# A change to a kernel

A Trainium2 kernel in raw Bass. Each change is traced through the code before it is run; then its result is given, and at the end why.

## The inputs

From the reference program:

~~~python
kernel_name = 'mk_xattn_ffn_d1_seqx_r8_26cd4e'
~~~

The reference program's inputs, by name, type and shape:

~~~text
x: float32 [8, 128, 128]
ctx_1024: float32 [8, 77, 128]
L0_xattn_wq: float32 [128, 128]
L0_xattn_wk: float32 [128, 128]
L0_xattn_wv: float32 [128, 128]
L0_xattn_wproj: float32 [128, 128]
L0_ffn_gate_w: float32 [32, 128]
L0_ffn_gate_bias: float32 [32]
L0_ffn_expert_gate: float32 [32, 64, 128]
L0_ffn_expert_up: float32 [32, 64, 128]
L0_ffn_expert_down: float32 [32, 128, 64]
L0_ffn_shared_gate: float32 [128, 128]
L0_ffn_shared_up: float32 [128, 128]
L0_ffn_shared_down: float32 [128, 128]
~~~

## The kernel

This version passes the check below.

~~~python
from contextlib import ExitStack
import concourse.bass as bass
from concourse import mybir
ALU = mybir.AluOpType
ACT = mybir.ActivationFunctionType
AX = mybir.AxisListType
F32 = mybir.dt.float32
I32 = mybir.dt.int32
BF16 = mybir.dt.bfloat16
F16 = mybir.dt.float16
P = 128
D = 128
B, S, SKV = 8, 128, 77
NH, HD = 16, 8
HALVES = 2
BH = B // HALVES * NH
TOK = B // HALVES * S
KV = B // HALVES * SKV
RR = S // NH
RL = TOK // P
C = D // HD
NKEY = SKV * C
CH = 4
CB = 2
CHUNKS = BH // (CH * CB)
NT = HALVES * CHUNKS
BUF = 3
NE = 32
NG = 4
TOPK = 8
PAIRS = NE // 2
UNITS = PAIRS + 1
ROUTED_SCALING = 2.5
EPS = 1e-5
XSCALE = 4096.0
WSCALE = 16384.0
SCALE = float(HD) ** -0.5
LN4096 = 8.317766166719343
PARTS = 3
ROWS = PARTS * PARTS * HD
VC = 3 * HD + 1
def block_kernel(nc, x, ctxT, wattn, gwT, gbias, eg, eu, ed, cf32, cbf16, cf16, csel, out):
    kd = nc.dram_tensor("kd", (HALVES, PARTS, HD, C, KV), BF16).ap()
    vd = nc.dram_tensor("vd", (B, HD, C, SKV), F32).ap()
    qd = nc.dram_tensor("qd", (HALVES, PARTS, HD, C, TOK), BF16).ap()
    od = nc.dram_tensor("od", (HALVES, C, RR, HD, BH), F32).ap()
    with ExitStack() as ctx:
        def sb(name, shape, dt=F32):
            return ctx.enter_context(nc.sbuf_tensor(name, shape, dt))
        def sem(name):
            return ctx.enter_context(nc.semaphore(name))
        x_sb = sb("x_sb", [P, HALVES, RL, D])
        ctx_sb = sb("ctx_sb", [P, HALVES, KV])
        wat = sb("wat", [P, 4, D])
        gw = sb("gw", [P, NE])
        gb = sb("gb", [P, NE])
        egu = sb("egu", [P, 2, UNITS, P])
        eds = sb("eds", [P, UNITS, P])
        VS = eds[0:B * HD].rearrange("p u m -> p (u m)")[:, 0:NKEY].rearrange("p (c n) -> p c n", c=C)
        cf = sb("cf", [P, P + NG * NG])
        cb = sb("cb", [P, P + CH * SKV], BF16)
        ch = sb("ch", [P, P], F16)
        sel = sb("sel", [3 * NE, PAIRS, P], BF16)
        identf = cf[:, 0:P]
        lower = cf[:, P:P + NG * NG]
        identb = cb[:, 0:P]
        maskneg = cb[:, P:P + CH * SKV]
        wall = sb("wall", [P, 2])
        wpow = sb("wpow", [P, 2])
        wfac = sb("wfac", [P, 2])
        winv = sb("winv", [P, 2])
        wh = sb("wh", [P, 2, UNITS * P], F16)
        wl = sb("wl", [P, 2, UNITS * P], F16)
        wmax = sb("wmax", [P, 2])
        wabs = wl[:, :, :].rearrange("p k n -> p (k n)").bitcast(F32)
        wsc = egu[:, :, :, :].rearrange("p k u m -> p k (u m)")
        stats = sb("stats", [P, HALVES * RL, 6])
        mv = sb("mv", [P, HALVES * RL, 2])
        lnv = sb("lnv", [P, HALVES * RL])
        lni = sb("lni", [P, HALVES * RL], I32)
        lny = sb("lny", [P, HALVES * RL])
        lnt = sb("lnt", [P, HALVES * RL])
        xn = sb("xn", [P, HALVES * RL, D])
        xn2 = xn[:, :, :].rearrange("p (f r) d -> p f r d", f=HALVES)
        y = xn2
        xnT = sb("xnT", [P, HALVES, TOK])
        xn2T = xnT
        xh = sb("xh", [P, HALVES, TOK], F16)
        xl = sb("xl", [P, HALVES, TOK], F16)
        QT = sb("QT", [P, HALVES, PARTS, TOK], BF16)
        KT = sb("KT", [P, HALVES, PARTS, KV], BF16)
        VT = sb("VT", [P, HALVES * KV])
        res = sb("res", [P, HALVES * KV])
        Sm = sb("Sm", [P, BUF, CB, CH, SKV])
        x1 = sb("x1", [P, HALVES, RL, D])
        vres = Sm.rearrange("p b g i j -> p (b g i j)")[:, 0:2 * TOK].rearrange("p (b n) -> p b n", b=2)
        qres = x1[:, 1].rearrange("p l d -> p (l d)")
        QS = sb("QS", [ROWS, HALVES, C * RR, BH], BF16)
        KS = sb("KS", [P, HALVES, C, KV], BF16)
        P32 = KS[:, 0].rearrange("p c n -> p (c n)").bitcast(F32)[:, 0:BUF * CB * CH * SKV]\
            .rearrange("p (b g i j) -> p b g i j", b=BUF, g=CB, i=CH)
        KR = sb("KR", [ROWS, B, NKEY], BF16)
        VR = sb("VR", [B * HD, NKEY])
        VV = sb("VV", [SKV, B * NH, VC], BF16)
        mx = sb("mx", [P, BUF, CB * CH])
        Ph = sb("Ph", [P, BUF, CB, CH, SKV], F16)
        Pl = sb("Pl", [P, BUF, CB, CH, SKV], F16)
        PT = sb("PT", [SKV, 2, 2, CB * CH * P], F16)
        osum = sb("osum", [P, 2, CB * CH, HD])
        oden = sb("oden", [P, 2, CB * CH])
        On = QT[:, :].rearrange("p f a n -> p (f a n)").bitcast(F32)[:, 0:HALVES * HD * BH]\
            .rearrange("p (f e n) -> p f e n", f=HALVES, e=HD)
        CT = sb("CT", [P, HALVES, RR, BH])
        bias12 = sb("bias12", [P, 1])
        wres = sb("wres", [P, RL, NE])
        gs = sb("gs", [P, RL, NE])
        ge = wres
        gsc = sb("gsc", [P, RL, NE])
        th = sb("th", [P, 6, RL * NG * 4])
        grp = sb("grp", [P, RL, NG])
        cmp = sb("cmp", [P, 2, RL, NG, NG])
        gcnt = sb("gcnt", [P, RL, NG])
        msk = sb("msk", [P, RL, NE])
        top8 = sb("top8", [P, RL, 8])
        repl = sb("repl", [P, RL, NE])
        wgt = sb("wgt", [P, RL, NE])
        wsum = sb("wsum", [P, RL])
        w3 = sb("w3", [P, RL, 3, NE], BF16)
        W3T = sb("W3T", [3 * NE, HALVES, TOK], BF16)
        flat = egu[:, :, :, :].rearrange("p k u m -> p (k u m)")
        sg, h1, hw = (flat[:, 2 * TOK * i:2 * TOK * (i + 1)].rearrange("p (b n) -> p b n", b=2) for i in range(3))
        ps = ctx.enter_context(nc.psum_tensor("ps", [P, 8, 512], F32))
        MISC = 7
        s_cf = sem("s_cf")
        s_x = [sem(f"s_x{i}") for i in range(HALVES)]
        s_ctx = sem("s_ctx")
        s_gw = sem("s_gw")
        s_eg = sem("s_eg")
        s_eu = sem("s_eu")
        k_high = sem("k_high")
        k_rest = sem("k_rest")
        k_middle = sem("k_middle")
        s_ed = sem("s_ed")
        s_cb = sem("s_cb")
        consts_set = sem("consts_set")
        k1_ordered = sem("k1_ordered")
        dve = sem("dve")
        wmax_ready = sem("wmax_ready")
        wall_ready = sem("wall_ready")
        wfac_ready = sem("wfac_ready")
        whigh_ready = sem("whigh_ready")
        wlow_ready = sem("wlow_ready")
        xn_ready = sem("xn_ready")
        xnT_psum = sem("xnT_psum")
        xnT_ready = sem("xnT_ready")
        k_psum = sem("k_psum")
        v_psum = sem("v_psum")
        q_psum = sem("q_psum")
        k_split = sem("k_split")
        v_copied = sem("v_copied")
        q_split = sem("q_split")
        k_dram = [sem(f"k_dram{i}") for i in range(HALVES)]
        v_dram = sem("v_dram")
        q_dram = sem("q_dram")
        o_dram = sem("o_dram")
        k_spread = [sem(f"k_spread{i}") for i in range(HALVES)]
        v_spread = sem("v_spread")
        q_spread = [sem(f"q_spread{i}") for i in range(HALVES)]
        c_spread = [sem(f"c_spread{i}") for i in range(HALVES)]
        k_ordered = sem("k_ordered")
        v_ordered = sem("v_ordered")
        vT_psum = sem("vT_psum")
        v_split = sem("v_split")
        scores_ready = sem("scores_ready")
        scores_used = sem("scores_used")
        exps_ready = sem("exps_ready")
        low_ready = sem("low_ready")
        pT_psum = sem("pT_psum")
        pT_high = sem("pT_high")
        pT_low = sem("pT_low")
        pv_ready = sem("pv_ready")
        o_ready = sem("o_ready")
        proj_psum = sem("proj_psum")
        xn2_ready = sem("xn2_ready")
        xn2T_psum = sem("xn2T_psum")
        xn2T_ready = sem("xn2T_ready")
        xlow_ready = sem("xlow_ready")
        logits_psum = sem("logits_psum")
        gscore_ready = sem("gscore_ready")
        w3_ready = sem("w3_ready")
        w3T_psum = sem("w3T_psum")
        w3T_ready = sem("w3T_ready")
        g_psum = sem("g_psum")
        u_psum = sem("u_psum")
        wb_psum = sem("wb_psum")
        silu_ready = sem("silu_ready")
        h_ready = sem("h_ready")
        down_done = sem("down_done")
        y_ready = sem("y_ready")
        s_out = sem("s_out")
        def token_view(t, hf, rh):
            v = t.rearrange("(f n) s d -> f (n s) d", f=HALVES)[hf]
            return v.rearrange("(a h l) d -> h a l d", h=2, l=RL)[rh]
        WN, W_EARLY, WLOW0 = 8, 2, 6
        LOW_ACT = 6
        PER_OP, PER_OP1 = 6, 5
        POST = {0: dict(proj=10, turn=12, logits=13),
                1: dict(proj=2, turn=7, logits=9, w3=15)}
        block = ctx.enter_context(nc.Block())
        @block.sync
        def _(sp):
            def load_rows(hf):
                for rh in range(2):
                    sp.dma_start(x_sb[64 * rh:64 * rh + 64, hf], token_view(x, hf, rh)).then_inc(s_x[hf], 16)
            load_rows(0)
            sp.dma_start(ctx_sb[:, :, :], ctxT).then_inc(s_ctx, 16)
            sp.dma_start(wat[:, :, :], wattn).then_inc(s_ctx, 16)
            sp.dma_start(cf[:, :], cf32).then_inc(s_cf, 16)
            load_rows(1)
            sp.dma_start(egu[:, 0], eg).then_inc(s_eg, 16)
            sp.dma_start(egu[:, 1], eu).then_inc(s_eu, 16)
            sp.dma_start(cb[:, :], cbf16).then_inc(s_cb, 16)
            sp.dma_start(ch[:, :], cf16).then_inc(s_cb, 16)
            sp.wait_ge(k_split, 1)
            for hf in range(HALVES):
                sp.dma_start(kd[hf].rearrange("a e c n -> (e c) a n"), KT[:, hf]).then_inc(k_dram[hf], 16)
            sp.wait_ge(v_copied, 1)
            sp.dma_start(vd.rearrange("b e c n -> (e c) b n"), VT[:, :]).then_inc(v_dram, 16)
            def spread_keys(hf):
                sp.wait_ge(k_dram[hf], 16)
                for i in range(PARTS):
                    sp.dma_start(KS[PARTS * HD * i:PARTS * HD * (i + 1), hf].rearrange("p c n -> p (c n)"),
                                 kd[hf].rearrange("a e c n -> e a (c n)")).then_inc(k_spread[hf], 16)
            def store_queries(hf):
                sp.wait_ge(q_split, hf + 1)
                sp.dma_start(qd[hf].rearrange("a e c n -> (e c) a n"), QT[:, hf]).then_inc(q_dram, 16)
            def spread_queries(hf):
                sp.wait_ge(q_dram, 16 * (hf + 1))
                sp.dma_start(QS[:, hf].rearrange("p c n -> p (c n)"),
                             qd[hf].rearrange("a e c n -> (a e) (c n)").unsqueeze(1)
                             .broadcast_to([PARTS * HD, PARTS, C * TOK])).then_inc(q_spread[hf], 16)
            spread_keys(0)
            store_queries(0)
            sp.wait_ge(v_dram, 16)
            sp.dma_start(VS, vd.rearrange("b e c n -> (b e) c n")).then_inc(v_spread, 16)
            spread_keys(1)
            spread_queries(0)
            store_queries(1)
            spread_queries(1)
            sp.dma_start(gw[:, :], gwT).then_inc(s_gw, 16)
            sp.dma_start(gb[:, :], gbias.partition_broadcast(P)).then_inc(s_gw, 16)
            sp.dma_start(sel[:, :, :], csel).then_inc(s_gw, 16)
            sp.wait_ge(v_ordered, 1)
            sp.dma_start(eds[:, :, :], ed).then_inc(s_ed, 16)
            for hf in range(HALVES):
                sp.wait_ge(o_ready, CHUNKS * (hf + 1))
                sp.dma_start(od[hf].rearrange("c r e n -> (c r) e n"), On[:, hf]).then_inc(o_dram, 16)
                sp.wait_ge(o_dram, 16 * (hf + 1))
                sp.dma_start(CT[:, hf], od[hf].rearrange("c r e n -> e c r n")).then_inc(c_spread[hf], 16)
            for hf in range(HALVES):
                sp.wait_ge(y_ready, hf + 1)
                for rh in range(2):
                    sp.dma_start(token_view(out, hf, rh), y[64 * rh:64 * rh + 64, hf]).then_inc(s_out, 16)
            sp.wait_ge(s_out, 16 * 2 * HALVES)
        def evacuate_low(t, engine, copy):
            engine.wait_ge(pT_psum, t + 1)
            if t >= 2:
                engine.wait_ge(pv_ready, t - 1)
            copy(PT[:, t % 2, 1, :].bitcast(F32), ps[0:SKV, 5, :]).then_inc(pT_low, 1)
        @block.gpsimd
        def _(pool):
            nc.gpsimd.memset(bias12[:, :], LN4096).then_inc(consts_set, 1)
            pool.wait_ge(consts_set, 1)
            nc.gpsimd.memset(VV[:, :, VC - 1:VC], 1.0).then_inc(consts_set, 1)
            pool.wait_ge(wmax_ready, 2)
            nc.gpsimd.partition_all_reduce(wall[:, :], wmax[:, :], P, bass.bass_isa.ReduceOp.max).then_inc(wall_ready, 1)
            pool.wait_ge(wall_ready, 1)
            pool.wait_ge(k_spread[1], 16 * PARTS)
            for t in range(NT):
                pool.wait_ge(exps_ready, t + 1)
                if t:
                    pool.wait_ge(low_ready, t)
                if t >= BUF:
                    pool.wait_ge(pT_psum, t - BUF + 1)
                nc.gpsimd.tensor_tensor(Pl[:, t % BUF], P32[:, t % BUF], Ph[:, t % BUF], ALU.subtract)\
                    .then_inc(low_ready, 1)
                if t < 6:
                    b, a = 4 + t // 3, 26 * (t % 3)
                    e = min(a + 26, SKV)
                    pool.wait_ge(low_ready, t + 1)
                    nc.gpsimd.tensor_copy(KR[:, b, C * a:C * e].rearrange("p (r c) -> p r c", c=C),
                                          KS[0:ROWS, 1, :, SKV * (b - 4) + a:SKV * (b - 4) + e].rearrange("p c r -> p r c"))\
                        .then_inc(k1_ordered, 1)
                    pool.wait_ge(k1_ordered, t + 1)
                if WLOW0 <= t < WLOW0 + WN:
                    f = t - WLOW0
                    a, b = f * UNITS * P // WN, (f + 1) * UNITS * P // WN
                    pool.wait_ge(whigh_ready, f + 1)
                    pool.wait_ge(low_ready, t + 1)
                    nc.gpsimd.tensor_tensor(wl[:, :, a:b], wsc[:, :, a:b], wh[:, :, a:b], ALU.subtract)\
                        .then_inc(wlow_ready, 1)
                    pool.wait_ge(wlow_ready, f + 1)
        @block.scalar
        def _(act):
            def key_order(batches):
                for b in batches:
                    n = SKV * (b % 4)
                    i = nc.scalar.copy(KR[:, b].rearrange("p (r c) -> p r c", c=C),
                                       KS[0:ROWS, b // 4, :, n:n + SKV].rearrange("p c r -> p r c"))
                i.then_inc(k_ordered, 1)
            def exps(t):
                act.wait_ge(scores_used, t + 1)
                if t >= BUF:
                    act.wait_ge(pT_psum, t - BUF + 1)
                    act.wait_ge(low_ready, t - BUF + 1)
                b = t % BUF
                nc.scalar.activation(Ph[:, b], Sm[:, b], ACT.Exp, bias=bias12[:, 0:1], scale=SCALE)
                nc.scalar.activation(P32[:, b], Sm[:, b], ACT.Exp, bias=bias12[:, 0:1], scale=SCALE)\
                    .then_inc(exps_ready, 1)
            def weights_high(f):
                a, b = f * UNITS * P // WN, (f + 1) * UNITS * P // WN
                for k in range(2):
                    nc.scalar.activation(wh[:, k, a:b], wsc[:, k, a:b], ACT.Copy, scale=wfac[:, k:k + 1])
                    i = nc.scalar.activation(wsc[:, k, a:b], wsc[:, k, a:b], ACT.Copy, scale=wfac[:, k:k + 1])
                i.then_inc(whigh_ready, 1)
            def post(hf, at):
                step = POST[hf]
                if at == step["turn"]:
                    act.wait_ge(xn2T_psum, hf + 1)
                    nc.scalar.copy(xn2T[:, hf], ps[:, MISC, :])
                    nc.scalar.mul(xh[:, hf], ps[:, MISC, :], XSCALE).then_inc(xn2T_ready, 1)
                if at == step["logits"]:
                    act.wait_ge(logits_psum, hf + 1)
                    if hf:
                        act.wait_ge(w3_ready, hf)
                    logits = ps[:, MISC, 0:RL * NE].rearrange("p (r e) -> p r e", e=NE)
                    if hf:
                        nc.scalar.activation(gs[:, :, :], logits, ACT.Sigmoid).then_inc(gscore_ready, 1)
                    else:
                        nc.scalar.activation(ge[:, :, :], logits, ACT.Exp, scale=-1.0).then_inc(gscore_ready, 1)
                if at == step.get("w3", NT):
                    act.wait_ge(w3T_psum, hf + 1)
                    nc.scalar.copy(W3T[:, hf], ps[0:3 * NE, MISC, 0:TOK // 2].bitcast(BF16)).then_inc(w3T_ready, 1)
            act.wait_ge(k_psum, 1)
            nc.scalar.copy(KT[:, :, 0], ps[:, 2:4, 0:KV]).then_inc(k_high, 1)
            act.wait_ge(k_rest, 1)
            nc.scalar.copy(KT[:, :, 1], res[:, :].rearrange("p (f n) -> p f n", f=HALVES)).then_inc(k_middle, 1)
            def magnitudes(k, loaded):
                act.wait_ge(loaded, 16)
                if k:
                    act.wait_ge(wmax_ready, 1)
                nc.scalar.activation(wabs, wsc[:, k], ACT.Abs, accum_out=wmax[:, k:k + 1]).then_inc(wmax_ready, 1)
            def rows_turned(hf):
                act.wait_ge(xnT_psum, hf + 1)
                nc.scalar.copy(xnT[:, hf], ps[:, 3 * hf, :]).then_inc(xnT_ready, 1)
            rows_turned(0)
            act.wait_ge(v_psum, 1)
            nc.scalar.copy(VT[:, :].rearrange("p (f n) -> p f n", f=HALVES), ps[:, 4:6, 0:KV]).then_inc(v_copied, 1)
            magnitudes(0, s_eg)
            magnitudes(1, s_eu)
            act.wait_ge(v_spread, 16)
            nc.scalar.copy(VR[:, :].rearrange("p (r c) -> p r c", c=C), VS.rearrange("p c r -> p r c")).then_inc(v_ordered, 1)
            rows_turned(1)
            act.wait_ge(k_spread[0], 16 * PARTS)
            key_order([2, 3])
            act.wait_ge(wfac_ready, 1)
            for f in range(W_EARLY):
                weights_high(f)
            act.wait_ge(consts_set, 1)
            exps(0)
            for t in range(NT):
                if t + 1 < NT:
                    exps(t + 1)
                act.wait_ge(pT_psum, t + 1)
                if t >= 2:
                    act.wait_ge(pv_ready, t - 1)
                nc.scalar.copy(PT[:, t % 2, 0, :].bitcast(F32), ps[0:SKV, 4, :]).then_inc(pT_high, 1)
                if t >= LOW_ACT:
                    evacuate_low(t, act, nc.scalar.copy)
                if t in (1, 3):
                    act.wait_ge(k_spread[1], 16 * PARTS)
                    key_order([6 + t // 2])
                if W_EARLY + t < WN:
                    weights_high(W_EARLY + t)
                post(0, t)
            for hf in range(HALVES):
                for u in range(UNITS):
                    n = hf * UNITS + u
                    act.wait_ge(g_psum, n + 1)
                    if n >= 2:
                        act.wait_ge(h_ready, n - 1)
                    nc.scalar.activation(sg[:, n % 2], ps[:, n % 2, :], ACT.Silu, scale=winv[:, 0:1]).then_inc(silu_ready, 1)
                    if n == 1:
                        post(0, NT)
                    if hf == 0 and u:
                        post(1, u - 1)
        @block.vector
        def _(v):
            steps = [0]
            def link(ins):
                steps[0] += 1
                ins.then_inc(dve, 1)
                v.wait_ge(dve, steps[0])
            def after(ins):
                steps[0] += 1
                n = steps[0]
                ins.then_inc(dve, 1)
                yield
                v.wait_ge(dve, n)
            def row_stats(tiles):
                n = len(tiles)
                for r in range(n):
                    i = nc.vector.bn_stats(stats[:, r], tiles[r])
                    if r % 2:
                        yield from after(i)
                for r in range(n):
                    i = nc.vector.bn_aggr(mv[:, r], stats[:, r])
                yield from after(i)
                var, guess, y, t = lnv[:, 0:n], lni[:, 0:n], lny[:, 0:n], lnt[:, 0:n]
                yield from after(nc.vector.tensor_scalar(var, mv[:, 0:n, 1], EPS, None, ALU.add))
                yield from after(nc.vector.tensor_scalar(guess, var.bitcast(I32), 1, None, ALU.logical_shift_right))
                yield from after(nc.vector.tensor_scalar(y.bitcast(I32), guess, -1.0, 1597463007.0, ALU.mult, ALU.add))
                for _ in range(3):
                    yield from after(nc.vector.tensor_tensor(t, y, y, ALU.mult))
                    yield from after(nc.vector.scalar_tensor_tensor(out=t, in0=t, scalar=-0.5, in1=var, op0=ALU.mult, op1=ALU.mult))
                    yield from after(nc.vector.scalar_tensor_tensor(out=y, in0=t, scalar=1.5, in1=y, op0=ALU.add, op1=ALU.mult))
            def normalise_row(dst, src, r):
                return nc.vector.tensor_scalar(dst, src, mv[:, r, 0:1], lny[:, r:r + 1], ALU.subtract, ALU.mult)
            def split3(hi, mid, lo, src, tmp, done):
                yield from after(nc.vector.tensor_copy(hi, src))
                yield from after(nc.vector.tensor_tensor(tmp, src, hi, ALU.subtract))
                yield from after(nc.vector.tensor_copy(mid, tmp))
                nc.vector.tensor_tensor(lo, tmp, mid, ALU.subtract).then_inc(done, 1)
                yield
            def keys_split():
                rest = res[:, :].rearrange("p (f n) -> p f n", f=HALVES)
                v.wait_ge(k_high, 1)
                nc.vector.tensor_tensor(rest, ps[:, 2:4, 0:KV], KT[:, :, 0], ALU.subtract).then_inc(k_rest, 1)
                yield
                v.wait_ge(k_middle, 1)
                nc.vector.tensor_tensor(KT[:, :, 2], rest, KT[:, :, 1], ALU.subtract).then_inc(k_split, 1)
                yield
            def values_split(bank):
                src = ps[0:SKV, 4 + bank, :].rearrange("p (h b e) -> p h b e", h=NH // 2, b=B)
                part = [VV[:, :].rearrange("p (b h) k -> p h b k", h=NH)[:, NH // 2 * bank:NH // 2 * (bank + 1), :, HD * k:HD * (k + 1)]
                        for k in range(3)]
                tmp = vres[0:SKV, bank].rearrange("p (h b e) -> p h b e", h=NH // 2, b=B)
                yield from split3(part[0], part[1], part[2], src, tmp, v_split)
            def key_order(batches):
                for b in batches:
                    i = nc.vector.tensor_copy(KR[:, b].rearrange("p (r c) -> p r c", c=C),
                                              KS[0:ROWS, 0, :, SKV * b:SKV * (b + 1)].rearrange("p c r -> p r c"))
                i.then_inc(k_ordered, 1)
            def shift(t):
                v.wait_ge(scores_ready, t + 1)
                if t >= BUF:
                    v.wait_ge(exps_ready, t - BUF + 1)
                sc = ps[:, 2 * (t % 2):2 * (t % 2) + 2, 0:CH * SKV].rearrange("p g (i j) -> p g i j", j=SKV)
                m = mx[:, t % BUF].rearrange("p (g i) -> p g i", g=CB)
                link(nc.vector.tensor_reduce(m, sc, axis=AX.X, op=ALU.max))
                nc.vector.tensor_tensor(Sm[:, t % BUF], sc, m.unsqueeze(3).broadcast_to([P, CB, CH, SKV]),
                                        ALU.subtract).then_inc(scores_used, 1)
            def divide(t):
                hf, k = t // CHUNKS, t % CHUNKS
                v.wait_ge(pv_ready, t + 1)
                if t >= 2:
                    v.wait_ge(o_ready, t - 1)
                n = CB * CH
                o = ps[:, 6, 0:32 * n].rearrange("p (i k) -> p i k", k=32)
                s, d = osum[:, t % 2], oden[:, t % 2]
                nc.vector.reciprocal(d, o[:, :, VC - 1])
                link(nc.vector.tensor_reduce(s, o[:, :, 0:3 * HD].rearrange("p i (a e) -> p i e a", a=3), axis=AX.X, op=ALU.add))
                nc.vector.tensor_tensor(On[:, hf, :, n * k:n * (k + 1)].rearrange("p e i -> p i e"), s,
                                        d.unsqueeze(2).broadcast_to([P, n, HD]), ALU.mult).then_inc(o_ready, 1)
            def weight_factors():
                v.wait_ge(wall_ready, 1)
                link(nc.vector.tensor_scalar(wpow[:, :], wall[:, :], 2.0 ** -60, None, ALU.max))
                link(nc.vector.tensor_scalar(wpow[:, :].bitcast(I32), wpow[:, :].bitcast(I32), 0x7F800000, None,
                                             ALU.bitwise_and))
                nc.vector.tensor_scalar(winv[:, :], wpow[:, :], 1.0 / (WSCALE * XSCALE), None, ALU.mult)
                link(nc.vector.reciprocal(wfac[:, :], wpow[:, :]))
                nc.vector.tensor_scalar(wfac[:, :], wfac[:, :], WSCALE, None, ALU.mult).then_inc(wfac_ready, 1)
            def gate_scores(hf):
                v.wait_ge(gscore_ready, hf + 1)
                if hf == 0:
                    yield from after(nc.vector.tensor_scalar(ge[:, :, :], ge[:, :, :], 1.0, None, ALU.add))
                    yield from after(nc.vector.reciprocal(gs[:, :, :], ge[:, :, :]))
                yield from after(nc.vector.tensor_tensor(gsc[:, :, :], gs[:, :, :], gb[:, :].unsqueeze(1).broadcast_to([P, RL, NE]), ALU.add))
                hi = gsc[:, :, :].rearrange("p r (g k) -> p (r g) k", g=NG)
                lo = None
                n = NE // NG // 2
                k = 0
                while n >= 1:
                    a, b = hi[:, :, 0:n], hi[:, :, n:2 * n]
                    nh = th[:, 2 * (k % 2), 0:RL * NG * n].rearrange("p (q n) -> p q n", n=n)
                    nl = th[:, 2 * (k % 2) + 1, 0:RL * NG * n].rearrange("p (q n) -> p q n", n=n)
                    tl = th[:, 4, 0:RL * NG * n].rearrange("p (q n) -> p q n", n=n)
                    tm = th[:, 5, 0:RL * NG * n].rearrange("p (q n) -> p q n", n=n)
                    nc.vector.tensor_tensor(nh, a, b, ALU.max)
                    if lo is None:
                        yield from after(nc.vector.tensor_tensor(nl, a, b, ALU.min))
                    else:
                        nc.vector.tensor_tensor(tl, a, b, ALU.min)
                        yield from after(nc.vector.tensor_tensor(tm, lo[:, :, 0:n], lo[:, :, n:2 * n], ALU.max))
                        yield from after(nc.vector.tensor_tensor(nl, tl, tm, ALU.max))
                    hi, lo = nh, nl
                    n //= 2
                    k += 1
                g3 = grp[:, :, :]
                yield from after(nc.vector.tensor_tensor(g3, hi.rearrange("p (r g) n -> p r (g n)", r=RL),
                                             lo.rearrange("p (r g) n -> p r (g n)", r=RL), ALU.add))
            def gate_weights(hf):
                g3 = grp[:, :, :]
                other = g3.unsqueeze(2).broadcast_to([P, RL, NG, NG])
                own = g3.unsqueeze(3).broadcast_to([P, RL, NG, NG])
                nc.vector.tensor_tensor(cmp[:, 0], other, own, ALU.is_gt)
                yield from after(nc.vector.tensor_tensor(cmp[:, 1], other, own, ALU.is_equal))
                low4 = lower.rearrange("p (i j) -> p i j", i=NG).unsqueeze(1).broadcast_to([P, RL, NG, NG])
                yield from after(nc.vector.tensor_tensor(cmp[:, 1], cmp[:, 1], low4, ALU.mult))
                yield from after(nc.vector.tensor_reduce(gcnt[:, :, :].rearrange("p r g -> p (r g)"),
                                                         cmp[:, :].rearrange("p k r i j -> p (r i) k j"),
                                                         axis=AX.XY, op=ALU.add))
                yield from after(nc.vector.scalar_tensor_tensor(
                    out=msk[:, :, :].rearrange("p r (g k) -> p (r g) k", g=NG),
                    in0=gcnt[:, :, :].rearrange("p r g -> p (r g)").unsqueeze(2).broadcast_to([P, RL * NG, NE // NG]),
                    scalar=1.5, in1=gsc[:, :, :].rearrange("p r (g k) -> p (r g) k", g=NG), op0=ALU.is_lt, op1=ALU.mult))
                for r in range(RL):
                    i = nc.vector.max(top8[:, r], msk[:, r])
                yield from after(i)
                for r in range(RL):
                    i = nc.vector.match_replace(out=repl[:, r], in_to_replace=top8[:, r], in_values=msk[:, r], imm_value=-3.0e38)
                yield from after(i)
                yield from after(nc.vector.tensor_tensor(repl[:, :, :], repl[:, :, :], msk[:, :, :], ALU.not_equal))
                yield from after(nc.vector.tensor_tensor(wgt[:, :, :], gs[:, :, :], repl[:, :, :], ALU.mult))
                yield from after(nc.vector.tensor_reduce(wsum[:, :], wgt[:, :, :], axis=AX.X, op=ALU.add))
                yield from after(nc.vector.tensor_scalar(wsum[:, :], wsum[:, :], 1e-20, 1.0 / ROUTED_SCALING, ALU.add, ALU.mult))
                yield from after(nc.vector.reciprocal(wsum[:, :], wsum[:, :]))
                if hf:
                    v.wait_ge(w3T_psum, hf)
                factor = wsum[:, :].unsqueeze(2).broadcast_to([P, RL, NE])
                nc.vector.tensor_tensor(w3[:, :, 0], wgt[:, :, :], factor, ALU.mult)
                yield from after(nc.vector.tensor_tensor(wgt[:, :, :], wgt[:, :, :], factor, ALU.mult))
                yield from after(nc.vector.tensor_tensor(wres[:, :, :], wgt[:, :, :], w3[:, :, 0], ALU.subtract))
                yield from after(nc.vector.tensor_copy(w3[:, :, 1], wres[:, :, :]))
                nc.vector.tensor_tensor(w3[:, :, 2], wres[:, :, :], w3[:, :, 1], ALU.subtract).then_inc(w3_ready, 1)
            now = [0]
            def from_step(hf, name):
                while now[0] < POST[hf][name] + hf:
                    yield
            def post(hf):
                yield from from_step(hf, "proj")
                v.wait_ge(proj_psum, hf + 1)
                yield from after(nc.vector.tensor_tensor(x1[:, hf].rearrange("p l d -> p (l d)"),
                                                         x_sb[:, hf].rearrange("p l d -> p (l d)"), ps[:, MISC, :], ALU.add))
                yield from row_stats([x1[:, hf, r] for r in range(RL)])
                for r in range(RL):
                    i = normalise_row(xn2[:, hf, r], x1[:, hf, r], r)
                    if r < RL - 1:
                        yield
                i.then_inc(xn2_ready, 1)
                yield
                v.wait_ge(xn2_ready, hf + 1)
                yield from from_step(hf, "turn")
                v.wait_ge(xn2T_ready, hf + 1)
                nc.vector.scalar_tensor_tensor(out=xl[:, hf], in0=ps[:, MISC, :], scalar=XSCALE, in1=xh[:, hf],
                                               op0=ALU.mult, op1=ALU.subtract).then_inc(xlow_ready, 1)
                yield
                yield from from_step(hf, "logits")
                yield from gate_scores(hf)
                yield from gate_weights(hf)
            def all_of(stage):
                for _ in stage:
                    pass
            def some_of(stage, n):
                for _ in range(n):
                    next(stage, None)
            def beside(stage, other):
                for _ in stage:
                    next(other, None)
            def together(*stages):
                while stages:
                    stages = [s for s in stages if next(s, NT) != NT]
            def rows_norm(hf):
                v.wait_ge(s_x[hf], 32)
                if hf:
                    v.wait_ge(xn_ready, hf)
                yield from row_stats([x_sb[:, hf, r] for r in range(RL)])
                for r in range(RL):
                    i = normalise_row(xn[:, RL * hf + r], x_sb[:, hf, r], r)
                i.then_inc(xn_ready, 1)
                yield
            def queries_split(hf):
                v.wait_ge(q_psum, hf + 1)
                yield from split3(QT[:, hf, 0], QT[:, hf, 1], QT[:, hf, 2], ps[:, 6 + hf, :], qres[:, :], q_split)
            all_of(rows_norm(0))
            norm = rows_norm(1)
            beside(keys_split(), norm)
            beside(queries_split(0), norm)
            all_of(norm)
            weight_factors()
            v.wait_ge(k_spread[0], 16 * PARTS)
            key_order([0, 1])
            v.wait_ge(vT_psum, 1)
            together(values_split(0), values_split(1))
            v.wait_ge(v_split, 2)
            shift(0)
            shift(1)
            all_of(queries_split(1))
            stage = post(0)
            for t in range(NT):
                n = PER_OP if t > POST[0]["proj"] else 0
                if t >= 2:
                    if t == 2:
                        v.wait_ge(q_dram, 32)
                    divide(t - 2)
                    some_of(stage, n)
                if t + 2 < NT:
                    shift(t + 2)
                    some_of(stage, n)
                if t < LOW_ACT:
                    evacuate_low(t, v, nc.vector.tensor_copy)
                now[0] = t
                some_of(stage, n)
            divide(NT - 2)
            some_of(stage, PER_OP)
            divide(NT - 1)
            now[0] = NT
            for hf in range(HALVES):
                for u in range(UNITS):
                    m = hf * UNITS + u
                    n = PER_OP1 if hf == 0 and u > POST[1]["proj"] else 0
                    if m == 1:
                        all_of(stage)
                        stage, now[0] = post(1), 0
                    v.wait_ge(silu_ready, m + 1)
                    v.wait_ge(u_psum, m + 1)
                    if m >= 2:
                        v.wait_ge(down_done, m - 1)
                    up_dst = h1 if u else hw
                    i = nc.vector.scalar_tensor_tensor(out=up_dst[:, m % 2], in0=ps[:, 2 + m % 2, :], scalar=winv[:, 1:2],
                                                       in1=sg[:, m % 2], op0=ALU.mult, op1=ALU.mult)
                    if u:
                        part = after(i)
                        next(part)
                        some_of(stage, min(n, 1))
                        next(part, None)
                        v.wait_ge(wb_psum, hf * PAIRS + u)
                        i = nc.vector.tensor_tensor(hw[:, m % 2], h1[:, m % 2], ps[:, 4 + m % 2, :], ALU.mult)
                    i.then_inc(h_ready, 1)
                    now[0] = u
                    some_of(stage, n)
                if hf == 0:
                    now[0] = NT
                    all_of(stage)
                v.wait_ge(down_done, UNITS * (hf + 1))
                nc.vector.tensor_tensor(y[:, hf].rearrange("p l d -> p (l d)"),
                                        x1[:, hf].rearrange("p l d -> p (l d)"), ps[:, 6, :], ALU.add).then_inc(y_ready, 1)
        @block.tensor
        def _(pe):
            mm = nc.tensor.matmul
            pe.wait_ge(s_ctx, 32)
            for hf in range(HALVES):
                i = mm(ps[:, 2 + hf, 0:KV], wat[:, 1], ctx_sb[:, hf], start=True, stop=True)
            i.then_inc(k_psum, 1)
            pe.wait_ge(s_cf, 16)
            def queries(hf):
                pe.wait_ge(xn_ready, hf + 1)
                if hf:
                    pe.wait_ge(k_split, 1)
                for r in range(RL):
                    i = nc.tensor.transpose(ps[:, 3 * hf, P * r:P * (r + 1)], xn[:, RL * hf + r], identf)
                i.then_inc(xnT_psum, 1)
                if hf == 0:
                    for f in range(HALVES):
                        i = mm(ps[:, 4 + f, 0:KV], wat[:, 2], ctx_sb[:, f], start=True, stop=True)
                    i.then_inc(v_psum, 1)
                pe.wait_ge(xnT_ready, hf + 1)
                mm(ps[:, 6 + hf, :], wat[:, 0], xnT[:, hf], start=True, stop=True).then_inc(q_psum, 1)
            def values():
                pe.wait_ge(v_ordered, 1)
                for h in range(NH):
                    i = nc.tensor.transpose(ps[0:SKV, 4 + h // 8, 64 * (h % 8):64 * (h % 8) + 64],
                                            VR[:, SKV * h:SKV * (h + 1)], identf[0:B * HD, 0:B * HD])
                i.then_inc(vT_psum, 1)
            def scores(t):
                hf, k = t // CHUNKS, t % CHUNKS
                if t >= 2:
                    pe.wait_ge(scores_used, t - 1)
                if k == 0:
                    pe.wait_ge(q_spread[hf], 16)
                    pe.wait_ge(k_ordered, 2 + 2 * hf)
                    if hf:
                        pe.wait_ge(k1_ordered, 6)
                for g in range(CB):
                    bank = 2 * (t % 2) + g
                    mm(ps[:, bank, 0:CH * SKV], identb, maskneg, start=True, stop=False)
                    for i in range(CH):
                        n = CH * (CB * k + g) + i
                        h = n % NH
                        last = mm(ps[:, bank, SKV * i:SKV * (i + 1)], QS[:, hf, :, n],
                                  KR[:, hf * (B // HALVES) + n // NH, SKV * h:SKV * (h + 1)], start=False, stop=(i == CH - 1))
                last.then_inc(scores_ready, 1)
            def turn(t):
                pe.wait_ge(low_ready, t + 1)
                if t == 0:
                    pe.wait_ge(v_split, 2)
                if t >= 1:
                    pe.wait_ge(pT_high, t)
                    pe.wait_ge(pT_low, t)
                for part, src in ((0, Ph), (1, Pl)):
                    for q in range(CB * CH):
                        last = nc.tensor.transpose(ps[0:SKV, 4 + part, 64 * q:64 * (q + 1)].bitcast(F16),
                                                   src[:, t % BUF, q // CH, q % CH, :], ch[:, :])
                last.then_inc(pT_psum, 1)
            def weigh(t):
                hf, k = t // CHUNKS, t % CHUNKS
                pe.wait_ge(pT_high, t + 1)
                pe.wait_ge(pT_low, t + 1)
                if t >= 1:
                    pe.wait_ge(o_ready, t)
                else:
                    pe.wait_ge(q_split, 1)
                for q in range(CB * CH):
                    for part in range(2):
                        last = mm(ps[:, 6, 32 * q:32 * q + VC], PT[:, t % 2, part, P * q:P * (q + 1)],
                                  VV[:, CB * CH * t + q, :], start=(part == 0), stop=(part == 1))
                last.then_inc(pv_ready, 1)
            def post(hf, at):
                step = POST[hf]
                if at == step["proj"]:
                    pe.wait_ge(c_spread[hf], 16)
                    for r in range(RL):
                        last = mm(ps[:, MISC, P * r:P * (r + 1)],
                                  CT[:, hf, 2 * r:2 * r + 2, :].rearrange("p r n -> p (r n)"), wat[:, 3],
                                  start=True, stop=True)
                    last.then_inc(proj_psum, 1)
                if at == step["turn"]:
                    pe.wait_ge(xn2_ready, hf + 1)
                    for r in range(RL):
                        last = nc.tensor.transpose(ps[:, MISC, P * r:P * (r + 1)], xn2[:, hf, r], identf)
                    last.then_inc(xn2T_psum, 1)
                if at == step["logits"]:
                    pe.wait_ge(s_gw, 48)
                    pe.wait_ge(xlow_ready, hf + 1)
                    for r in range(RL):
                        last = mm(ps[:, MISC, NE * r:NE * (r + 1)], xn2T[:, hf, P * r:P * (r + 1)], gw[:, :],
                                  start=True, stop=True)
                    last.then_inc(logits_psum, 1)
                if at == step.get("w3", NT):
                    pe.wait_ge(w3_ready, hf + 1)
                    for r in range(RL):
                        last = nc.tensor.transpose(ps[0:3 * NE, MISC, 64 * r:64 * (r + 1)].bitcast(BF16),
                                                   w3[:, r].rearrange("p a e -> p (a e)"), identb)
                    last.then_inc(w3T_psum, 1)
            queries(0)
            values()
            queries(1)
            pe.wait_ge(s_cb, 32)
            for t in range(2):
                scores(t)
            for t in range(NT):
                if t + 2 < NT:
                    scores(t + 2)
                turn(t)
                if t >= 1:
                    weigh(t - 1)
                post(0, t)
            pe.wait_ge(wlow_ready, WN)
            pe.wait_ge(scores_used, NT)
            def up(n):
                hf, u = n // UNITS, (n % UNITS - 1) % UNITS
                if u == PAIRS:
                    pe.wait_ge(xlow_ready, hf + 1)
                for k, ready in ((0, g_psum), (1, u_psum)):
                    if n >= 2:
                        pe.wait_ge(h_ready if k else silu_ready, n - 1)
                    w, wlo = wh[:, k, P * u:P * (u + 1)], wl[:, k, P * u:P * (u + 1)]
                    o = ps[:, 2 * k + n % 2, :]
                    mm(o, w, xh[:, hf], start=True, stop=False)
                    mm(o, w, xl[:, hf], start=False, stop=False)
                    mm(o, wlo, xh[:, hf], start=False, stop=True).then_inc(ready, 1)
            def routing(n):
                hf, u = n // UNITS, n % UNITS - 1
                if u == 0:
                    pe.wait_ge(w3T_ready, hf + 1)
                if n == 1:
                    pe.wait_ge(pT_high, NT)
                    pe.wait_ge(pT_low, NT)
                if u >= 0:
                    mm(ps[:, 4 + n % 2, :], sel[:, u], W3T[:, hf], start=True, stop=True).then_inc(wb_psum, 1)
            def down(n):
                hf, at = n // UNITS, n % UNITS
                u = (at - 1) % UNITS
                pe.wait_ge(h_ready, n + 1)
                if at == 0:
                    if hf:
                        pe.wait_ge(y_ready, hf)
                    else:
                        pe.wait_ge(o_ready, NT)
                for r in range(RL):
                    last = mm(ps[:, 6, P * r:P * (r + 1)], hw[:, n % 2, P * r:P * (r + 1)], eds[:, u],
                              start=(at == 0 and r == 0), stop=(at == UNITS - 1 and r == RL - 1))
                last.then_inc(down_done, 1)
                if hf == 0:
                    post(1, at)
            up(0)
            weigh(NT - 1)
            pe.wait_ge(s_ed, 16)
            for n in range(HALVES * UNITS):
                if n + 1 < HALVES * UNITS:
                    up(n + 1)
                    if n == 0:
                        post(0, NT)
                    routing(n + 1)
                down(n)
def kernel(x, ctx_1024, L0_xattn_wq, L0_xattn_wk, L0_xattn_wv, L0_xattn_wproj, L0_ffn_gate_w, L0_ffn_gate_bias,
           L0_ffn_expert_gate, L0_ffn_expert_up, L0_ffn_expert_down, L0_ffn_shared_gate, L0_ffn_shared_up,
           L0_ffn_shared_down):
    import numpy as np
    import ml_dtypes
    import concourse.bacc as bacc
    from concourse.bass_utils import run_bass_kernel_spmd
    def a(t):
        return np.ascontiguousarray(t)
    x = a(x)
    ctxT = a(np.asarray(ctx_1024).reshape(B * SKV, D).T).reshape(D, HALVES, KV)
    def lane_first(t):
        return t.reshape(D, C, HD).transpose(0, 2, 1).reshape(D, D)
    wattn = [lane_first(np.asarray(w).T) for w in (L0_xattn_wq, L0_xattn_wk, L0_xattn_wv)]
    wattn = a(np.stack(wattn + [lane_first(np.asarray(L0_xattn_wproj)).T], 1))
    gwT = a(np.asarray(L0_ffn_gate_w).T)
    def rows(e, s):
        t = np.concatenate([np.asarray(e).reshape(-1, D), np.asarray(s)], 0)
        return a(t.T.reshape(D, UNITS, P))
    eg = rows(L0_ffn_expert_gate, L0_ffn_shared_gate)
    eu = rows(L0_ffn_expert_up, L0_ffn_shared_up)
    dn = np.concatenate([np.asarray(L0_ffn_expert_down).transpose(0, 2, 1).reshape(-1, D),
                         np.asarray(L0_ffn_shared_down).T], 0)
    ed = a(dn.reshape(UNITS, P, D).transpose(1, 0, 2))
    p = np.arange(P)
    r = p % RR
    query = C * (RL * (r % 2) + r // 2) + p // RR
    neg = np.where(np.arange(SKV)[None, :] > query[:, None], -1e30, 0.0)
    cbf16 = np.concatenate([np.eye(P)] + [neg] * CH, 1).astype(ml_dtypes.bfloat16)
    low = np.tril(np.ones((NG, NG)), -1).reshape(1, -1).repeat(P, 0)
    cf32 = np.concatenate([np.eye(P), low], 1).astype(np.float32)
    cf16 = np.eye(P).astype(np.float16)
    expert = 2 * np.arange(PAIRS)[:, None] + np.arange(P)[None, :] // 64
    csel = np.tile(np.arange(NE)[:, None, None] == expert[None], (3, 1, 1)).astype(ml_dtypes.bfloat16)
    arrays = {"x": x, "ctxT": ctxT, "wattn": wattn, "gwT": gwT, "gbias": a(L0_ffn_gate_bias), "eg": eg, "eu": eu,
              "ed": ed, "cf32": cf32, "cbf16": cbf16, "cf16": cf16, "csel": csel}
    nc = bacc.Bacc("TRN2", target_bir_lowering=False, num_devices=1)
    aps = [nc.dram_tensor(k, t.shape, mybir.dt.from_np(t.dtype), kind="ExternalInput").ap() for k, t in arrays.items()]
    out = nc.dram_tensor("out", (B, S, D), F32, kind="ExternalOutput").ap()
    block_kernel(nc, *aps, out)
    r = run_bass_kernel_spmd(nc, [arrays], core_ids=[0])
    return r.results[0]["out"]
~~~

## The check

Each version is built for the chip and then run in the instruction-level simulator with its race detector on. The run must end, and the outputs must be finite and agree with the reference within bounds. A version can fail by a data race, a semaphore race, a deadlock, NaN or inf, wrong values, a read of memory that it has not written, or a refusal by the build. The simulator fills memory that was never written with NaN and refuses most reads of bytes that still belong to an earlier tile.

## Change 1, to the kernel above

~~~diff
--- before.py
+++ after.py
@@ -93,7 +93,8 @@
         res = sb("res", [P, HALVES * KV])
         Sm = sb("Sm", [P, BUF, CB, CH, SKV])
         x1 = sb("x1", [P, HALVES, RL, D])
-        vres = Sm.rearrange("p b g i j -> p (b g i j)")[:, 0:2 * TOK].rearrange("p (b n) -> p b n", b=2)
+        CT = sb("CT", [P, HALVES, RR, BH])
+        vres = CT.rearrange("p f r n -> p f (r n)")
         qres = x1[:, 1].rearrange("p l d -> p (l d)")
         QS = sb("QS", [ROWS, HALVES, C * RR, BH], BF16)
         KS = sb("KS", [P, HALVES, C, KV], BF16)
@@ -110,7 +111,6 @@
         oden = sb("oden", [P, 2, CB * CH])
         On = QT[:, :].rearrange("p f a n -> p (f a n)").bitcast(F32)[:, 0:HALVES * HD * BH]\
             .rearrange("p (f e n) -> p f e n", f=HALVES, e=HD)
-        CT = sb("CT", [P, HALVES, RR, BH])
         bias12 = sb("bias12", [P, 1])
         wres = sb("wres", [P, RL, NE])
         gs = sb("gs", [P, RL, NE])
@@ -171,6 +171,8 @@
         v_ordered = sem("v_ordered")
         vT_psum = sem("vT_psum")
         v_split = sem("v_split")
+        v_rest = sem("v_rest")
+        v_middle = sem("v_middle")
         scores_ready = sem("scores_ready")
         scores_used = sem("scores_used")
         exps_ready = sem("exps_ready")
@@ -201,9 +203,8 @@
         def token_view(t, hf, rh):
             v = t.rearrange("(f n) s d -> f (n s) d", f=HALVES)[hf]
             return v.rearrange("(a h l) d -> h a l d", h=2, l=RL)[rh]
-        WN, W_EARLY, WLOW0 = 8, 2, 6
-        LOW_ACT = 6
-        PER_OP, PER_OP1 = 6, 5
+        WN, W_EARLY, W0, WLOW0, LOW_ACT, KEYS_ACT = 8, 1, 0, 6, 6, (8, 9)
+        PER_OP, PER_OP_END, PER_OP1 = 6, 3, 4
         POST = {0: dict(proj=10, turn=12, logits=13),
                 1: dict(proj=2, turn=7, logits=9, w3=15)}
         block = ctx.enter_context(nc.Block())
@@ -262,6 +263,10 @@
                 for rh in range(2):
                     sp.dma_start(token_view(out, hf, rh), y[64 * rh:64 * rh + 64, hf]).then_inc(s_out, 16)
             sp.wait_ge(s_out, 16 * 2 * HALVES)
+        def value_part(bank, k):
+            return VV[:, :].rearrange("p (b h) k -> p h b k", h=NH)[:, NH // 2 * bank:NH // 2 * (bank + 1), :, HD * k:HD * (k + 1)]
+        def value_rest(bank):
+            return vres[0:SKV, bank].rearrange("p (h b e) -> p h b e", h=NH // 2, b=B)
         def evacuate_low(t, engine, copy):
             engine.wait_ge(pT_psum, t + 1)
             if t >= 2:
@@ -275,6 +280,13 @@
             pool.wait_ge(wmax_ready, 2)
             nc.gpsimd.partition_all_reduce(wall[:, :], wmax[:, :], P, bass.bass_isa.ReduceOp.max).then_inc(wall_ready, 1)
             pool.wait_ge(wall_ready, 1)
+            for bank in range(2):
+                pool.wait_ge(v_rest, bank + 1)
+                nc.gpsimd.tensor_copy(value_part(bank, 1), value_rest(bank)).then_inc(v_middle, 1)
+                pool.wait_ge(v_middle, bank + 1)
+                nc.gpsimd.tensor_tensor(value_part(bank, 2), value_rest(bank), value_part(bank, 1), ALU.subtract)\
+                    .then_inc(v_split, 1)
+                pool.wait_ge(v_split, bank + 1)
             pool.wait_ge(k_spread[1], 16 * PARTS)
             for t in range(NT):
                 pool.wait_ge(exps_ready, t + 1)
@@ -377,11 +389,11 @@
                 nc.scalar.copy(PT[:, t % 2, 0, :].bitcast(F32), ps[0:SKV, 4, :]).then_inc(pT_high, 1)
                 if t >= LOW_ACT:
                     evacuate_low(t, act, nc.scalar.copy)
-                if t in (1, 3):
+                if t in KEYS_ACT:
                     act.wait_ge(k_spread[1], 16 * PARTS)
-                    key_order([6 + t // 2])
-                if W_EARLY + t < WN:
-                    weights_high(W_EARLY + t)
+                    key_order([6 + KEYS_ACT.index(t)])
+                if 0 <= t - W0 < WN - W_EARLY:
+                    weights_high(W_EARLY + t - W0)
                 post(0, t)
             for hf in range(HALVES):
                 for u in range(UNITS):
@@ -440,12 +452,12 @@
                 v.wait_ge(k_middle, 1)
                 nc.vector.tensor_tensor(KT[:, :, 2], rest, KT[:, :, 1], ALU.subtract).then_inc(k_split, 1)
                 yield
-            def values_split(bank):
+            def values_high(bank):
+                v.wait_ge(vT_psum, 1)
                 src = ps[0:SKV, 4 + bank, :].rearrange("p (h b e) -> p h b e", h=NH // 2, b=B)
-                part = [VV[:, :].rearrange("p (b h) k -> p h b k", h=NH)[:, NH // 2 * bank:NH // 2 * (bank + 1), :, HD * k:HD * (k + 1)]
-                        for k in range(3)]
-                tmp = vres[0:SKV, bank].rearrange("p (h b e) -> p h b e", h=NH // 2, b=B)
-                yield from split3(part[0], part[1], part[2], src, tmp, v_split)
+                yield from after(nc.vector.tensor_copy(value_part(bank, 0), src))
+                nc.vector.tensor_tensor(value_rest(bank), src, value_part(bank, 0), ALU.subtract).then_inc(v_rest, 1)
+                yield
             def key_order(batches):
                 for b in batches:
                     i = nc.vector.tensor_copy(KR[:, b].rearrange("p (r c) -> p r c", c=C),
@@ -600,15 +612,13 @@
             weight_factors()
             v.wait_ge(k_spread[0], 16 * PARTS)
             key_order([0, 1])
-            v.wait_ge(vT_psum, 1)
-            together(values_split(0), values_split(1))
-            v.wait_ge(v_split, 2)
+            together(values_high(0), values_high(1))
             shift(0)
             shift(1)
             all_of(queries_split(1))
             stage = post(0)
             for t in range(NT):
-                n = PER_OP if t > POST[0]["proj"] else 0
+                n = 0 if t <= POST[0]["proj"] else PER_OP if t < POST[0]["logits"] + 1 else PER_OP_END
                 if t >= 2:
                     if t == 2:
                         v.wait_ge(q_dram, 32)
@@ -622,7 +632,7 @@
                 now[0] = t
                 some_of(stage, n)
             divide(NT - 2)
-            some_of(stage, PER_OP)
+            some_of(stage, PER_OP_END)
             divide(NT - 1)
             now[0] = NT
             for hf in range(HALVES):
@@ -703,7 +713,7 @@
             def turn(t):
                 pe.wait_ge(low_ready, t + 1)
                 if t == 0:
-                    pe.wait_ge(v_split, 2)
+                    pe.wait_ge(v_rest, 2)
                 if t >= 1:
                     pe.wait_ge(pT_high, t)
                     pe.wait_ge(pT_low, t)
@@ -716,6 +726,8 @@
                 hf, k = t // CHUNKS, t % CHUNKS
                 pe.wait_ge(pT_high, t + 1)
                 pe.wait_ge(pT_low, t + 1)
+                if t == 0:
+                    pe.wait_ge(v_split, 2)
                 if t >= 1:
                     pe.wait_ge(o_ready, t)
                 else:
~~~

### Trace

1. The diff, hunk by hunk.
   - `CT` is declared earlier, and `vres` becomes a view of `CT` instead of `Sm`.
   - The old `CT` line goes.
   - Semaphores `v_rest` and `v_middle` are added.
   - Constants: `W_EARLY` goes 2→1, `W0 = 0`, `KEYS_ACT = (8, 9)`, `PER_OP_END = 3`, `PER_OP1` goes 5→4.
   - Helpers `value_part` and `value_rest` view `VV` and `vres`.
   - Pool gains a copy and a subtract per bank, touching `VV`, `vres`, `v_rest`, `v_middle`, `v_split`.
   - The Activation engine's `key_order` for batches 6 and 7 moves from t = 1, 3 to t = 8, 9, and the `weights_high` schedule is reindexed.
   - Vector's `values_split` becomes `values_high`, and Vector's `v_split` wait goes.
   - `stage` pacing changes.
   - PE's `turn(0)` waits for `v_rest` 2, and `weigh(0)` waits for `v_split` 2.

2. Shape and life of `vres`. RR = 128 // 16 = 8 and BH = 4 * 16 = 64, so `CT` is [128, 2, 8, 64] and `p f (r n)` gives [128, 2, 512]. That equals the old [128, 2, TOK] with TOK = 512. The allocation total does not move, apart from order. Could the load into `CT` overtake Pool's reads? The sync engine loads `CT[:, 0]` after `o_ready` 8 and `o_dram` 16. `o_ready` follows `pv_ready`, and the first `pv_ready` comes from `weigh(0)`, which has `pe.wait_ge(v_split, 2)`. Both Pool subtracts are therefore over. Closed.

3. Vector's part. `together(values_high(0), values_high(1))` issues copy bank 0, copy bank 1, a wait on `dve` for the first copy, subtract bank 0 (`v_rest` 1), a wait for the second copy, subtract bank 1 (`v_rest` 2). Each subtract reads `value_part(bank, 0)` after its own completion wait. Both increments come from one in-order engine, so Pool's wait for 1 is met by bank 0's alone. Does `shift(0)` still need a wait? It writes `Sm`, which no longer aliases `vres`, so the removed wait guarded nothing that remains.

4. Pool's part. Operands: `VV` bf16 [77, 8, 8, 8] with strides 25, 400, 1, and `vres` fp32 [77, 8, 8, 8]. All are in SBUF, so the Trainium skill's rule that GpSimd has no PSUM access is kept. The subtract has the same three free dims that Vector used. The copy is followed by `pool.wait_ge(v_middle, bank + 1)` before the subtract reads part 1, which meets the skill's warning that consecutive Pool instructions are no barrier between cores. While Pool writes parts 1 and 2 of bank 0, Vector reads part 0 of bank 1, which is different bytes. The ones column was written by an earlier Pool memset and is disjoint from both.

5. PSUM banks 4 and 5. `turn(0)` transposes into them. It now waits for `v_rest` 2, and the last Vector reads of both banks are exactly the two subtracts that give those counts. No collision. The first use of `VV` by PE is `weigh(0)`, guarded by `v_split` 2. Part 0 was complete before `v_rest`, on which Pool's instructions waited. Closed.

6. Does Pool's new block stall the start? `v_rest` needs `weight_factors` (`wall_ready`, already given by Pool), `k_spread[0]`, and `vT_psum`. The last needs `v_ordered` from the Activation engine, issued after `magnitudes` and `v_spread`. None of these needs a later Pool instruction. The start proceeds.

7. `weights_high`. f = 0 runs before the loop. In the loop `0 <= t - 0 < 7` gives f = 1..7 at t = 0..6. All eight chunks are covered once. Pool needs chunk f = 0 at t = 6, which was given long before. Closed.

8. The moved key order. CHUNKS = 64 // 8 = 8 and NT = 16. In `scores(t)`, `k == 0` holds at t = 0 and t = 8. At t = 8, hf = 1, and the lines are `pe.wait_ge(k_ordered, 2 + 2 * hf)`, that is 4, and `pe.wait_ge(k1_ordered, 6)`. Who increments `k_ordered`? Vector does once for [0, 1] and the Activation engine once for [2, 3], making 2. The other two come from the Activation engine's loop, formerly at t = 1 and 3, now at t = 8 (batch 6) and t = 9 (batch 7). Does PE ask for 4 before that?

9. PE's loop issues `scores(t + 2)` before `turn(t)`. At t = 6 it issues `scores(8)` and waits for `k_ordered` 4 with the count at 2. `turn(6)`, which gives `pT_psum` 7, stands behind it in the same stream.

10. The Activation engine's loop at t = 6: `exps(7)` waits for `scores_used` 8. `scores(7)` was issued at PE's t = 5 and `shift(7)` at Vector's t = 5, so this passes. Its low_ready and `pT_psum` waits (5 each) also pass. Then `act.wait_ge(pT_psum, t + 1)` asks for 7, which only `turn(6)` gives. The engine stops there, two iterations before `if t in KEYS_ACT` becomes true.

11. Can anything else free it? Pool supplies only `k1_ordered`, in iterations t = 0..5, reaching 6 and closing the other wait. Vector at t = 6 waits in `shift(8)` for `scores_ready` 9, from the blocked `scores(8)`. No other line increments `k_ordered`, and the diff leaves the threshold 4 in `scores` as it was. The cycle is PE `scores(8)` → Activation key order at t = 8, 9 → `pT_psum` 7 → PE `turn(6)`. It holds on every schedule.

12. The remaining pacing changes. `PER_OP_END` and `PER_OP1` alter how many generator steps of `post` Vector issues between other work. For the first half they begin at t = 11, after the stop at t = 6. They are not reached.

13. Weighing. The moved value split is ordered by `v_rest`, `v_middle` and `v_split`, and no race was found before iteration 6. The fault that is met is the circular wait of steps 8 to 11: PE wants `k_ordered` 4 for `scores(8)`, while its last two increments lie beyond a wait that PE itself must satisfy. The forecast is that the run never ends.

Verdict before the run: it deadlocks (chance of passing: 2 in 100).

### Result

The version deadlocked.

~~~text
DeadlockException: Deadlock detected!
simulate(): machine quiescent with 5 timeline(s) still parked — deadlock:
  Core 0: PE waits for ACT, ACT waits for PE.
  Core 0: PE is stuck at I-1655 (EventSemaphore, just before kernel.py:706): k_ordered (Sem141) is 2 and must be >= 4. ACT I-370 (TensorCopy, kernel.py:320) would add 1, but comes 22 instructions after I-338, where ACT is stuck; 1 more instruction would add to it.
  Core 0: ACT is stuck at I-338 (EventSemaphore, just before kernel.py:389): pT_psum (Sem151) is 6 and must be >= 7. PE I-1684 (Matmult, kernel.py:722) would add 1, but comes 27 instructions after I-1655, where PE is stuck; 9 more instructions would add to it.
  Core 0: DVE is stuck at I-766 (EventSemaphore, just before kernel.py:472): scores_ready (Sem147) is 8 and must be >= 9. PE I-1665 (Matmult, kernel.py:710) would add 1, but comes 10 instructions after I-1655, where PE is stuck; 7 more instructions would add to it.
  Core 0: SP is stuck at I-92 (DMACopy, kernel.py:258): o_ready (Sem155) is 5 and must be >= 8. DVE I-775 (TensorTensor, kernel.py:485) would add 1, but comes 6 instructions after I-766, where DVE is stuck; 10 more instructions would add to it.
  Core 0: PL is stuck at I-181 (EventSemaphore, just before kernel.py:297): exps_ready (Sem149) is 8 and must be >= 9. ACT I-351 (Activation, kernel.py:330) would add 1, but comes 10 instructions after I-338, where ACT is stuck; 7 more instructions would add to it.
~~~

## Trying a fix

Steps 8 to 11 found it: PE I-1655 in `scores(8)` needs `k_ordered` 4 with 2 given, while ACT stands at `pT_psum` 6 of 7. `KEYS_ACT = (8, 9)` is the fault. Both copies must precede PE's t = 6; (4, 5) is the latest such pair, keeping the postponement.

~~~diff
--- before.py
+++ after.py
@@ -204,5 +204,5 @@
             v = t.rearrange("(f n) s d -> f (n s) d", f=HALVES)[hf]
             return v.rearrange("(a h l) d -> h a l d", h=2, l=RL)[rh]
-        WN, W_EARLY, W0, WLOW0, LOW_ACT, KEYS_ACT = 8, 1, 0, 6, 6, (8, 9)
+        WN, W_EARLY, W0, WLOW0, LOW_ACT, KEYS_ACT = 8, 1, 0, 6, 6, (4, 5)
         PER_OP, PER_OP_END, PER_OP1 = 6, 3, 4
         POST = {0: dict(proj=10, turn=12, logits=13),
~~~

At t = 5 the Activation engine needs only `pT_psum` 6 from `turn(5)`, so `k_ordered` can reach 4 without anything that stands behind PE's wait in `scores(8)`. The two indices still select batches 6 and 7, and no space is added. The risk is the pacing that the stop hid: for the second half, `xn2_ready` comes on the twentieth generator step, at u = 7, where PE wants it after `down(7)`; the gate steps also fit. No second cycle appears. Chance of passing: 91 in 100.

The patched version passed the check.

The run confirms that batches 6 and 7 ordered at t = 4 and 5 cure the deadlock in the simulator; the patched version was not run on a chip. It gives up the postponement to t = 8, 9. "Both copies must precede PE's t = 6" holds only for the wait as written: batch 6 is first read in `scores(12)`, batch 7 in `scores(14)`, so staged waits there could mend it. "needs only `pT_psum` 6" omits `scores_used`, `low_ready`, `pv_ready`, `k_spread[1]`.

## Why change 1 failed

The deciding rule is in the code: each engine runs its own stream in order, so an increment that a consumer awaits must not stand behind a wait that only the consumer's later instructions can satisfy. Before the change the two increments stood at t = 1 and 3, and the turns they waited for came ahead of the prefetched `scores(8)`.

A chip would hang as well: the waits are unsatisfiable by program order, which the hang page of the Trainium skill names as a usual cause.

The trace in hindsight. The forecast before the first run was right, and steps 8 to 11 hold. Step 5 is false where it says "the last Vector reads of both banks are exactly the two subtracts": they are only the last before `turn(0)`. Vector reads bank 5 again in `evacuate_low` for t = 0..5, after its `pT_psum` wait, and reads both banks in the expert loop through `ps[:, 4 + m % 2, :]`. Step 12 is inexact: t = 11 is where the steps of `post(0)` begin, still with `PER_OP` = 6 at t = 11..13, and the changed count `PER_OP_END` first applies at t = 14; both lie after the stop. The patched version keeps the Pool value split, the `CT` alias and the `turn(0)` wait, so what steps 2 to 5 examine passes the check. The pacing left unreached in step 12 passes there too.

To carry over. When a producer inside one engine's loop is moved to a later trip, find the consumer's trip, including its prefetch (`scores(t + 2)`), and check that the producer's engine reaches the new place without a wait that only instructions behind the consumer's wait can satisfy, directly or through another engine. A wait that the consumer's engine has already satisfied, as `pT_psum` 6 is here, does no harm.
